# A change to a kernel

A Trainium2 kernel in raw Bass. Each change is traced through the code before it is run; then its result is given, and at the end why.

## The inputs

From the reference program:

~~~python
kernel_name = 'mk_decoder_preln_d1_seqx_r4_d7d0c3'
~~~

The reference program's inputs, by name, type and shape:

~~~text
x: float32 [16, 256, 256]
ctx_1024: float32 [16, 256, 256]
L0_attn_Wq: float32 [256, 256]
L0_attn_Wk: float32 [256, 256]
L0_attn_Wv: float32 [256, 256]
L0_attn_Wo: float32 [256, 256]
L0_attn_omega: float32 [128, 64]
L0_attn_W1: float32 [256, 1024]
L0_attn_b1: float32 [1024]
L0_attn_W2: float32 [1024, 256]
L0_attn_b2: float32 [256]
L0_attn_gamma: float32 [256]
L0_attn_beta: float32 [256]
L0_xattn_edge_index: int32 [2, 16]
L0_xattn_Wq: float32 [256, 256]
L0_xattn_bq: float32 [256]
L0_xattn_Wk: float32 [256, 256]
L0_xattn_bk: float32 [256]
L0_xattn_Wv: float32 [256, 256]
L0_xattn_bv: float32 [256]
L0_ffn_Wg: float32 [16, 256]
L0_ffn_W1: float32 [16, 256, 176]
L0_ffn_W2: float32 [16, 176, 256]
L0_ffn_W3: float32 [16, 256, 176]
~~~

## The kernel

This version passes the check below. Parts that the changes do not touch are left out, as marked.

~~~python
from contextlib import ExitStack
import concourse.bass as bass
from concourse import mybir
F32 = mybir.dt.float32
F32R = mybir.dt.float32r
I32 = mybir.dt.int32
ALU = mybir.AluOpType
ACT = mybir.ActivationFunctionType
AX_X = mybir.AxisListType.X
P = 128
LN_EPS = 1e-5
ATTN_LN_EPS = 1e6
FEAT_EPS = 1e-6
def decoder(nc, x, ctxT, WqT, WkT, Wv, Wo, omegaT, W1, b1, W2, b2, gamma, beta,
            xWqT, xbq, xWkT, xbk, xWvT, xbv, WgT, E1, E3, E2, out):
    NSEQ, S, D = x.shape
    DC = D // P
    TS = S // P
    NT = NSEQ * TS
# ... lines 20 to 23 left out
    NE = WgT.shape[1]
    INTER = E1.shape[2]
    IR = INTER - P
    TOPK = 2
    SLOT_TILES = NT * TOPK + NE
    NASSIGN = NT * P * TOPK
    SCORE_SCALE = float(D) ** -0.5
    PHI_SCALE = float(M) ** -0.5
    PROJ_SCALE = float(DH) ** -0.25
    V1W = DH + 1
    ATW = S + P
    assert DC == 2 and TS == 2 and H * P == 512 and M == P and FC == 8
    xn3_dram = nc.dram_tensor("xn3_rows", (NT * P, D), F32, kind="Internal").ap()
    y_dram = nc.dram_tensor("expert_rows", (NASSIGN + SLOT_TILES * P, D), F32, kind="Internal").ap()
# ... lines 38 to 43 stand in the diff
        def sb(name, shape, dt=F32):
            return stack.enter_context(nc.sbuf_tensor(name, shape, dt))
        def sem(name):
            return stack.enter_context(nc.semaphore(name))
        X = sb("X", [P, NT, D])
        wg_sb = sb("wg_sb", [P, DC, NE])
# ... lines 50 to 56 left out
        ident = sb("ident", [P, P])
        mask = sb("mask", [P, ATW])
        before = sb("before", [P, P])
        ones = sb("ones", [P, P])
        halfneg = sb("halfneg", [P, TS])
# ... lines 62 to 73 stand in the diff
        rstd = sb("rstd", [P, 4, TS])
        nmax = sb("nmax", [P, 4, H])
        den = sb("den", [P, TS, H])
        rden = sb("rden", [P, TS, H])
# ... lines 78 to 93 stand in the diff
            return scope.enter_context(nc.sbuf_tensor(name, shape, dt))
        def pair(name, n):
            return tuple(sb1(f"{name}_{part}", [P, n], F32R)[:, :] for part in ("hi", "lo"))
        def cut(tiles, pattern, **sizes):
            return tuple(t.rearrange(pattern, **sizes) for t in tiles)
# ... lines 99 to 117 left out
        xnT, hT, attnT = (cut(pair(n, DC * S), "p (c s) -> p c s", c=DC) for n in ("xnT", "hT", "attnT"))
        xn_next, xn, attn, y, xn2, pr, xn3, xn3T, ctx_raw = (sb1(n, [P, TS, D])[:, :, :] for n in (
# ... lines 120 to 125 stand in the diff
        e2a_sb = sb("e2a_sb", [P, NE, D])[:, :, :]
        e2b_sb = sb("e2b_sb", [P, NE, D])[:, :, :]
        fill = freed_cols - DC * NE * 2 * INTER - 2 * NE * D
        assert fill > 0
        sb("fill", [P, fill])
        narrow = sb("narrow", [P, 17 * 512])
        place = [0]
# ... lines 133 to 144 stand in the diff
        xg = carve(GB * D).rearrange("p (u d) -> p u d", u=GB)
        yg = carve(GB * D).rearrange("p (u d) -> p u d", u=GB)
        xgT = carve(2 * D).rearrange("p (u c s) -> p u c s", u=2, c=DC)
        silu = carve(2 * INTER).rearrange("p (u i) -> p u i", u=2)
        hid = carve(2 * INTER).rearrange("p (u i) -> p u i", u=2)
        hidT = carve(2 * 2 * P).rearrange("p (u c s) -> p u c s", u=2, c=2)
        gidx = sb("gidx", [P, GB], I32)
        sidx = sb("sidx", [P, GB], I32)
        place[0] = 0
        YB = 4
        yl = carve(YB * TS * TOPK * D).rearrange("p (u t j d) -> p u t j d", u=YB, t=TS, j=TOPK)
        ps = stack.enter_context(nc.psum_tensor("ps", [P, 8, 512], F32))
# ... lines 157 to 159 left out
        x_loaded, ctx_loaded, xn3_stored = sem("x_loaded"), sem("ctx_loaded"), sem("xn3_stored")
        blank, const_ready = sem("blank"), sem("const_ready")
# ... lines 162 to 174 left out
        v_ps, v1_ready = sem("v_ps"), sem("v1_ready")
# ... lines 176 to 185 left out
        score_ps, snmax_ready, pr_ready, rsum_ready = sem("score_ps"), sem("snmax_ready"), sem("pr_ready"), sem("rsum_ready")
        v2_ps, v2_ready, prT_ps, prT_ready = sem("v2_ps"), sem("v2_ready"), sem("prT_ps"), sem("prT_ready")
# ... lines 188 to 196 stand in the diff
        xgT_ps, xgT_ready, e13_ps, silu_ready, hid_ready, hidT_ps, hidT_ready, e2_ps, yg_ready = (sem(n) for n in (
            "xgT_ps", "xgT_ready", "e13_ps", "silu_ready", "hid_ready", "hidT_ps", "hidT_ready", "e2_ps", "yg_ready"))
# ... lines 199 to 217 stand in the diff
            with eng.Fori(1, SLOT_TILES // GB - 1) as g:
                for u in range(GB):
                    step(g * GB + u, u, False)
            for u in range(GB):
                step(SLOT_TILES - GB + u, u, True)
        def first(n):
            return isinstance(n, int) and n == 0
        def tiles_of(seq):
            return bass.ds(seq * TS, TS)
        block = stack.enter_context(nc.Block())
        @block.sync
        def _(sp):
            def load(dst, src, s):
                sp.dma_start(dst, src).then_inc(s, 16)
            def load_x(n):
                if not first(n):
                    sp.wait_ge(x_loaded, n * 16)
                sp.dma_start(X[:, tiles_of(n), :], x_v[:, tiles_of(n), :]).then_inc(x_loaded, 16)
# ... lines 236 to 251 left out
            load(bq_sb[:, :], xbq, cross_loaded)
            load(bk_sb[:, :], xbk, cross_loaded)
# ... lines 254 to 259 stand in the diff
                    for n, w in enumerate((E1, E3)):
                        load(e13_sb[:, c, :, n * INTER:(n + 1) * INTER],
# ... lines 262 to 268 stand in the diff
                    if not (isinstance(b, int) and b == NSEQ - 1):
                        sp.wait_ge(ctx_ready, b + 1)
                        sp.dma_start(ctx_raw, ctx_v[:, bass.ds(b + 1, 1), :, :]
                                     .rearrange("p b c s -> p (b c) s")).then_inc(ctx_loaded, 16)
                    sp.wait_ge(xn3_ready, b + 1)
                    sp.dma_start(xn3_v[:, tiles_of(b), :], xn3).then_inc(xn3_stored, 16)
                if isinstance(i, int) and i == NSEQ:
                    load_experts()
            in_turns(sp, turn)
            for u in range(GB):
                sp.wait_ge(scattered[u], 16 * (SLOT_TILES // GB))
            sp.wait_ge(yg_ready, SLOT_TILES)
            def fetch(n, u):
                if not (isinstance(n, int) and n < YB):
                    sp.wait_ge(sum_ready, n - YB + 1)
# ... lines 284 to 291 left out
        def _(pool):
            pool.memset(ones[:, :], 1.0).then_inc(blank, 1)
            pool.memset(halfneg[:, :], -0.5).then_inc(const_ready, 1)
            pool.memset(eps_ln[:, :], LN_EPS).then_inc(const_ready, 1)
            pool.memset(eps_attn[:, :], ATTN_LN_EPS).then_inc(const_ready, 1)
            pool.memset(feat_eps[:, :], FEAT_EPS).then_inc(const_ready, 1)
            pool.memset(v1[:, :, :, DH:V1W], 1.0).then_inc(const_ready, 1)
            pool.memset(mask[:, :], 1.0).then_inc(blank, 1)
            pool.wait_ge(blank, 2)
            pool.affine_select(out=ident[:, :], in_=ones[:, :], compare_op=ALU.is_equal, fill=0.0, base=0,
                               pattern=[[-1, P]], channel_multiplier=1).then_inc(const_ready, 1)
            pool.affine_select(out=before[:, :], in_=ones[:, :], compare_op=ALU.is_gt, fill=0.0, base=0,
                               pattern=[[1, P]], channel_multiplier=-1).then_inc(const_ready, 1)
            for lo in (0, S):
# ... lines 306 to 320 stand in the diff
            def root(n, seq, eps):
                pool.wait_ge(mv_ready[n], seq + 1)
                pool.tensor_tensor(veps[:, n, :], mv[:, n, :, 1], eps[:, :], ALU.add).then_inc(veps_ready[n], 1)
                pool.wait_ge(veps_ready[n], seq + 1)
                pool.tensor_tensor(rstd[:, n, :], veps[:, n, :], halfneg[:, :], ALU.pow).then_inc(rstd_ready[n], 1)
            def add_bias(seq, row, after, done):
                hold(pool, after, seq + 1)
                xs = X[:, tiles_of(seq), :]
                pool.tensor_tensor(xs, xs, row[:, :].unsqueeze(1).broadcast_to([P, TS, D]), ALU.add).then_inc(done, 1)
            def split_ctx(seq):
                hold(pool, ctx_loaded, (seq + 1) * 16)
# ... lines 332 to 338 stand in the diff
                        hold(pool, y_ready, a)
                    pool.tensor_copy(xn, xn_next).then_inc(xn_kept, 1)
                    add_bias(a, b2_sb, xn_ready, xb2_ready)
                if isinstance(i, int) and i == 1:
                    pool.wait_ge(split_lo, N_SPLIT)
                    split_ctx(0)
                if b is not None:
                    add_bias(b, bv_sb, xn2_ready, xbv_ready)
# ... lines 347 to 352 stand in the diff
                    root(3, b, eps_ln)
                if f is not None:
                    root(2, f, eps_ln)
                if a is not None:
# ... lines 357 to 362 stand in the diff
                if not (isinstance(s, int) and s < GB):
                    hold(pool, xgT_ps, s - GB + 1)
                pool.tensor_copy(gidx[:, u:u + 1], gath_i[:, bass.ds(s, 1)]).then_inc(gidx_ready, 1)
                hold(pool, gidx_ready, s + 1)
                pool.indirect_dma_start(xg[:, u, :], None, xn3_dram, bass.IndirectOffsetOnAxis(gidx[:, u:u + 1], 0))\
                    .then_inc(gathered[u], 16)
            def scatter(s, u):
                if not (isinstance(s, int) and s < GB):
                    hold(pool, scattered[u], (s - u) * PER)
                pool.tensor_copy(sidx[:, u:u + 1], scat_i[:, bass.ds(s, 1)]).then_inc(sidx_ready, 1)
# ... lines 373 to 386 left out
            for u in range(GB):
                pool.wait_ge(scattered[u], 16 * (SLOT_TILES // GB))
        @block.tensor
        def _(pe):
            def mm(out_, lhsT, rhs, start=True, stop=True):
                return pe.matmul(out_, lhsT, rhs, start=start, stop=stop)
# ... lines 393 to 417 left out
            pe.wait_ge(const_ready, N_CONST)
            for n in range(2):
                for c in range(DC):
                    for h in range(H):
                        lo = n * H * D + h * D + c * P
                        last = mm(ps[:, 2 * n + c, h * M:(h + 1) * M], raw_wT[:, lo:lo + P], raw_wT[:, 2 * H * D:])
                    last.then_inc(fused_ps, 1)
# ... lines 425 to 431 stand in the diff
                def project(g, w):
                    t = g % TS
# ... lines 434 to 446 left out
                if b is not None:
                    pe.wait_ge(ctx_ready, b + 1)
                    by_feature(7, ctx, xwk).then_inc(k_ps, 1)
                    if not first(b):
                        pe.wait_ge(logit_ready, b)
# ... lines 452 to 464 left out
                if b is not None:
                    pe.wait_ge(kT_ready, b + 1)
                    pe.wait_ge(qT_ready, b + 1)
                    for t in range(TS):
# ... lines 469 to 472 left out
                if f is not None:
# ... lines 474 to 479 stand in the diff
                    ffn_in(2, 0)
# ... lines 481 to 512 left out
                if a is not None:
                    pe.wait_ge(qpT_ready, a + 1)
                    pe.wait_ge(kpT_ready, a + 1)
                    for h in range(H):
                        mm(ps[:, h, 0:S], kpT[:, h, 0:P], qpT[:, h, :])
                        mm(ps[:, h, S:ATW], kpT[:, h, P:S], qpT[:, h, P:S]).then_inc(aT_ps, 1)
                if f is not None:
                    ffn_out(1, 0, FC // 2)
                if a is not None:
                    pe.wait_ge(v1_ready, a + 1)
                    for h in range(H):
# ... lines 524 to 526 left out
                        mm(ps[:, 1, col], aT[:, h, P:S], v1[:, 0, h, :], True, False)
                        last = mm(ps[:, 1, col], aT[:, h, S:ATW], v1[:, 1, h, :], False, True)
# ... lines 529 to 534 left out
                if a is not None:
# ... lines 536 to 541 stand in the diff
                    for t in range(TS):
                        for c in range(DC):
                            last = mm(ps[:, 6, t * NE:(t + 1) * NE], xn3T[:, c, t * P:(t + 1) * P], wg_sb[:, c, :],
# ... lines 545 to 549 left out
                if first(i):
                    pe.wait_ge(ffn_loaded, 16 * 6)
                    for ff in range(FC):
                        for c in range(DC):
                            last = mm(ps[:, 4, ff:ff + 1], raw_w1[:, c, ff * P:(ff + 1) * P], bet_sb[:, c:c + 1],
                                      c == 0, c == DC - 1)
# ... lines 556 to 575 stand in the diff
            def expert_of(s):
                return pe.value_load(expert_i[0:1, bass.ds(s, 1)], min_val=0, max_val=NE - 1)
            def turn_rows(s, u):
                pe.wait_ge(gathered[u], (s - u) * PER + 16)
                for c in range(DC):
                    last = pe.transpose(ps[:, u % 2, c * P:(c + 1) * P], xg[:, u, c * P:(c + 1) * P], ident[:, :])
# ... lines 582 to 589 left out
            def turn_hidden(s, u):
                pe.wait_ge(hid_ready, s + 1)
                pe.transpose(ps[:, 4 + u % 2, 0:P], hid[:, u % 2, 0:P], ident[:, :])
                pe.transpose(ps[0:IR, 4 + u % 2, P:2 * P], hid[:, u % 2, P:INTER], ident[:, :]).then_inc(hidT_ps, 1)
# ... lines 594 to 616 left out
        def _(act):
            def copy(out_, in_):
                return act.activation(out_, in_, ACT.Copy)
            def bank(n):
                return ps[:, n, :].rearrange("p (a b) -> p a b", a=2)
            act.wait_ge(const_ready, N_CONST)
            for n, w in enumerate((wq, wk)):
# ... lines 624 to 626 left out
            def copy_next(a):
                act.wait_ge(xnT_ps, a + 1)
                copy(xnT[0], bank(5)).then_inc(xnT_hi, 1)
            act.wait_ge(attn_loaded, 16 * 2)
# ... lines 631 to 637 stand in the diff
                        .then_inc(v1_ready, 1)
# ... lines 639 to 660 left out
                if b is not None:
                    act.wait_ge(xn2T_ps, b + 1)
                    copy(xn2T[0], bank(6)).then_inc(xn2T_hi, 1)
                if a is not None:
                    features(0)
                if f is not None:
                    act.wait_ge(zT_ps, f + 1)
                    copy(hT[0], bank(4)).then_inc(hT_hi, 1)
# ... lines 669 to 674 left out
                    features(1)
# ... lines 676 to 681 stand in the diff
                    for t in range(TS):
# ... lines 683 to 686 left out
                    hidden(1, 3)
# ... lines 688 to 693 stand in the diff
                if a is not None:
                    features(2)
                    features(3)
                if b is not None:
                    act.wait_ge(prT_ps, b + 1)
                    copy(prT[0], bank(7)).then_inc(prT_hi, 1)
# ... lines 700 to 705 left out
                if b is not None:
                    act.wait_ge(xn3T_ps, b + 1)
                    copy(xn3T, bank(7)).then_inc(xn3T_ready, 1)
                if a is not None:
                    act.wait_ge(attnT_ps, a + 1)
                    copy(attnT[0], bank(2)).then_inc(attnT_hi, 1)
                if nxt is not None:
                    copy_next(nxt)
                if first(i):
# ... lines 715 to 718 left out
                    for c in range(2):
                        half = slice(c * FC // 2, (c + 1) * FC // 2)
                        copy(w2[0][:, half, :], raw_w2[:, half, :]).then_inc(split_hi, 1)
                    act.wait_ge(cross_loaded, 16 * 7)
                    act.mul(xwq[0], raw_xq[:, :, :], SCORE_SCALE).then_inc(split_hi, 1)
                    copy(xwk[0], raw_xk[:, :, :]).then_inc(split_hi, 1)
# ... lines 725 to 731 stand in the diff
                if not (isinstance(s, int) and s < 2):
# ... lines 733 to 735 left out
            def rows_out(s, u):
# ... lines 737 to 739 left out
                copy(yg[:, u, :], ps[:, 6 + u % 2, 0:D]).then_inc(yg_ready, 1)
# ... lines 741 to 748 left out
            with act.Fori(0, NSEQ) as n:
                act.wait_ge(sum_ready, n + 1)
                act.dma_start(out_v[:, tiles_of(n), :], X[:, tiles_of(n), :]).then_inc(out_stored, 16)
            act.wait_ge(out_stored, 16 * NSEQ)
        @block.vector
        def _(dve):
# ... lines 755 to 773 left out
            def rest(dst, whole, hi, waits, value, done):
                dve.wait_ge(waits, value)
                dve.tensor_tensor(dst, whole, hi.bitcast(F32), ALU.subtract).then_inc(done, 1)
            def rest_biased(dst, whole, bias, hi, waits, value, done):
# ... lines 778 to 782 left out
            dve.wait_ge(const_ready, N_CONST)
# ... lines 784 to 786 left out
            for n, w in enumerate((wq, wk)):
                for c in range(DC):
                    dve.wait_ge(split_hi, 2 * n + c + 1)
                    dve.scalar_tensor_tensor(w[1][:, c, :], ps[:, 2 * n + c, :], PROJ_SCALE,
                                             w[0][:, c, :].bitcast(F32), ALU.mult, ALU.subtract).then_inc(split_lo, 1)
            for n, (w, raw) in enumerate(((wv, raw_v), (wo, raw_o))):
                rest(w[1], raw[:, :, :], w[0], split_hi, 5 + n, split_lo)
# ... lines 794 to 800 stand in the diff
                                      negate=True).then_inc(nmax_ready, 1)
                def hidden(g):
                    rest(fT[1][:, 2 * g:2 * g + 2, :], relu[:, g % 2], fT[0][:, 2 * g:2 * g + 2, :],
# ... lines 804 to 814 left out
                if f is not None:
# ... lines 816 to 826 stand in the diff
                if f is not None:
# ... lines 828 to 853 left out
                if a is not None:
                    for h in range(H):
                        dve.wait_ge(aT_ps, a * 4 + (h + 1))
                        dve.tensor_tensor(aT[:, h, :], ps[:, h, 0:ATW], mask[:, :], ALU.mult).then_inc(aT_ready, 1)
# ... lines 858 to 860 left out
                if nxt is not None:
                    dve.wait_ge(xn_kept, nxt)
                    ln_apply(0, nxt, lambda t: x_tile(nxt, t), xn_next, xn_ready)
                if b is not None:
                    if not first(b):
                        dve.wait_ge(xn3_stored, b * 16)
                    ln_apply(3, b, lambda t: x_tile(b, t), xn3, xn3_ready)
                if a is not None:
                    num = ps[:, 0:TS, 0:H * V1W].rearrange("p t (h d) -> p t h d", h=H)
                    dve.wait_ge(num_ps, a + 1)
                    dve.tensor_scalar(den[:, :, :], num[:, :, :, DH], FEAT_EPS, None, ALU.add).then_inc(den_ready, 1)
# ... lines 872 to 878 left out
                if nxt is not None:
                    rest_next(nxt)
                if f is not None:
                    dve.wait_ge(w2_ps, f + 1)
                    dve.wait_ge(xb2_ready, f + 1)
                    xs = X[:, tiles_of(f), :]
                    dve.tensor_tensor(xs, bank(4), xs, ALU.add).then_inc(x1_ready, 1)
                    hold(dve, x1_ready, f + 1)
# ... lines 887 to 893 stand in the diff
                    dve.wait_ge(xn_kept, a + 1)
                    dve.tensor_tensor(y, bank(3), xn, ALU.add).then_inc(y_ready, 1)
                    hold(dve, y_ready, a + 1)
# ... lines 897 to 899 left out
                if first(i):
# ... lines 901 to 909 left out
                    dve.scalar_tensor_tensor(xwq[1], raw_xq[:, :, :], SCORE_SCALE, xwq[0].bitcast(F32),
                                             ALU.mult, ALU.subtract).then_inc(split_lo, 1)
                    rest(xwk[1], raw_xk[:, :, :], xwk[0], split_hi, 12, split_lo)
                    rest(xwv[1], raw_xv[:, :, :], xwv[0], split_hi, 13, split_lo)
                    dve.tensor_scalar(bq_sb[:, :], bq_sb[:, :], SCORE_SCALE, None, ALU.mult).then_inc(split_lo, 1)
                    dve.wait_ge(b1_ps, 1)
                    dve.tensor_tensor(b1_sb[:, :], ps[:, 4, 0:FC], b1_sb[:, :], ALU.add).then_inc(b1_ready, 1)
            in_turns(dve, turn)
            steps = [0]
            def then(ins):
# ... lines 920 to 998 stand in the diff
            then(dve.tensor_tensor(scat_f[:, :], table[:, :], gath_f[:, :], ALU.add))
            then(dve.tensor_scalar(scat_i[:, :], scat_f[:, :], -1.0, None, ALU.add))
            then(dve.tensor_scalar(gath_j[:, :], table[:, :], -1.0, 0.0, ALU.add, ALU.max))
            dve.tensor_scalar(gath_i[:, :], gath_j[:, :], 1, None, ALU.logical_shift_right).then_inc(plan_ready, 1)
            dve.wait_ge(plan_ready, 1)
# ... lines 1004 to 1081 left out
~~~

## The check

Each version is built for the chip and then run in the instruction-level simulator with its race detector on. The run must end, and the outputs must be finite and agree with the reference within bounds. A version can fail by a data race, a semaphore race, a deadlock, NaN or inf, wrong values, a read of memory that it has not written, or a refusal by the build. The simulator fills memory that was never written with NaN and refuses most reads of bytes that still belong to an earlier tile. The race detector takes semaphore waits and drains, with what follows from them, as order. Queue order serves between TensorE's matmuls and transposes, except in the row-tile case below; on another engine it does not order a compute instruction's write after an earlier compute instruction's read, whatever the distance. It also counts as data races, when nothing orders them, two engines on one PSUM bank and 32-partition quadrant, reads included; two matmuls from different row tiles of one tiling mode into one bank and quadrant; and two Pool instructions in which different Q7 cores both read or both write the same 16 partitions, the cores being counted from each operand's start partition. A wait on an engine's compute instruction covers its earlier compute instructions. Most reads of SBUF or PSUM bytes last written under another tensor's name are refused, padding included.

## Change 1, to the kernel above

~~~diff
--- before.py
+++ after.py
@@ -38,6 +38,9 @@
     x_v = x.rearrange("b (t p) d -> p (b t) d", p=P)
     out_v = out.rearrange("b (t p) d -> p (b t) d", p=P)
     ctx_v = ctxT.rearrange("b (c p) s -> p b c s", p=P)
+    TABLE_ROWS = NE * NT + 1
+    table_dram = nc.dram_tensor("assignments", (TABLE_ROWS, P), F32, kind="Internal").ap()
+    table_flat = table_dram.rearrange("r (c o) -> (r c) o", o=1)
     xn3_v = xn3_dram.rearrange("(t p) d -> p t d", p=P)
     y_v = y_dram[0:NASSIGN, :].rearrange("(t p j) d -> p t (j d)", p=P, j=TOPK)
     with ExitStack() as stack:
@@ -62,12 +65,19 @@
         eps_ln = sb("eps_ln", [P, TS])
         eps_attn = sb("eps_attn", [P, TS])
         feat_eps = sb("feat_eps", [P, 1])
-        iota_slot = sb("iota_slot", [P, P])
-        iota_tile = sb("iota_tile", [P, SLOT_TILES])
-        iota_back = sb("iota_back", [P, NE])
+        back = sb("back", [P, TS, NE])
+        part_no = sb("part_no", [P, 1])
+        place0 = sb("place0", [P, NE])
         assign_no = sb("assign_no", [P, NT, TOPK])
         dump_no = sb("dump_no", [P, SLOT_TILES])
-        logits = sb("logits", [P, NT, NE])
+        logits, eq, masked, oh, upto = (sb(n, [P, TS, NE]) for n in ("logits", "eq", "masked", "oh", "upto"))
+        hot = sb("hot", [P, TOPK, TS, NE])
+        best, pick = sb("best", [P, TOPK, TS]), sb("pick", [P, TOPK, TS])
+        counts = sb("counts", [P, 2 * TS, NE])
+        carry = sb("carry", [P, TS, NE])
+        sums = sb("sums", [P, TOPK, TS, NE])
+        place_i = sb("place_i", [P, TOPK, TS], I32)
+        assign = sb("assign", [P, TS * TOPK])
         stat = sb("stat", [P, 4, TS, 6])
         mv = sb("mv", [P, 4, TS, 2])
         veps = sb("veps", [P, 4, TS])
@@ -78,16 +88,16 @@
         snmax = sb("snmax", [P, TS])
         ssum = sb("ssum", [P, TS])
         rsum = sb("rsum", [P, TS])
-        best1, best2, pick1, pick2, gap, egap, gden, gate1, gate2 = (sb(n, [P, NT]) for n in (
-            "best1", "best2", "pick1", "pick2", "gap", "egap", "gden", "gate1", "gate2"))
+        gap, egap, gden, gate1, gate2 = (sb(n, [P, NT]) for n in ("gap", "egap", "gden", "gate1", "gate2"))
         need_i, need_s = sb("need_i", [P, NE], I32), sb("need_s", [P, NE], I32)
-        need, cum_a, cum_b, base = (sb(n, [P, NE]) for n in ("need", "cum_a", "cum_b", "base"))
-        slot = sb("slot", [P, NT, TOPK])
-        slot_i, slot_hi_i, slot_lo_i = (sb(n, [P, NT, TOPK], I32) for n in ("slot_i", "slot_hi_i", "slot_lo_i"))
-        slot_hi, slot_lo = sb("slot_hi", [P, NT, TOPK]), sb("slot_lo", [P, NT, TOPK])
+        total, need, cum_a, cum_b, ended, ended_need = (sb(n, [P, NE]) for n in (
+            "total", "need", "cum_a", "cum_b", "ended", "ended_need"))
+        expert_of_tile, first_tile, row_f, row_g = (sb(n, [P, 1]) for n in (
+            "expert_of_tile", "first_tile", "row_f", "row_g"))
+        row_i = sb("row_i", [P, 1], I32)
+        by_tile = sb("by_tile", [P, P])
         table, empty, scat_f, gath_f = (sb(n, [P, SLOT_TILES]) for n in ("table", "empty", "scat_f", "gath_f"))
         scat_i, gath_i, gath_j = (sb(n, [P, SLOT_TILES], I32) for n in ("scat_i", "gath_i", "gath_j"))
-        expert_f = sb("expert_f", [P, SLOT_TILES])
         expert_i = sb("expert_i", [1, SLOT_TILES], I32)
         early_scope = ExitStack()
         def sb1(name, shape, dt=F32, scope=early_scope):
@@ -120,6 +130,7 @@
             "xn_next", "xn", "attn", "y", "xn2", "pr", "xn3", "xn3T", "ctx_raw"))
         relu = sb1("relu", [P, 2, 2, S])
         v1 = sb1("v1", [P, TS, H, V1W])
+        zero_rows = relu[:, :, :, :].rearrange("p a b s -> p (a b s)")[:, 0:TABLE_ROWS]
         aT = phi[:, :, :, :].rearrange("p g h m -> p (g h m)")[:, 0:H * ATW].rearrange("p (h s) -> p h s", h=H)
         early_scope.close()
         e13_sb = sb("e13_sb", [P, DC, NE, 2 * INTER])
@@ -133,12 +144,6 @@
         def carve(n):
             place[0] += n
             return narrow[:, place[0] - n:place[0]]
-        oh1, oh2, oh, masked, tmp_a, tmp_b, tot = (carve(NT * NE).rearrange("p (t e) -> p t e", e=NE) for _ in range(7))
-        HB = 4
-        hot_slot = carve(HB * P).rearrange("p (u s) -> p u s", u=HB)
-        hot_tile = carve(HB * SLOT_TILES).rearrange("p (u s) -> p u s", u=HB)
-        early = carve(SLOT_TILES * NE).rearrange("p (s e) -> p s e", e=NE)
-        place[0] = 0
         GB = 8
         PER = 16 // GB
         LAG = 2
@@ -188,9 +193,14 @@
         av_ps, xbv_ready, x2_ready = sem("av_ps"), sem("xbv_ready"), sem("x2_ready")
         xn3T_ps, xn3T_ready = sem("xn3T_ps"), sem("xn3T_ready")
         logit_ps, logit_ready = sem("logit_ps"), sem("logit_ready")
+        chosen = sem("chosen")
+        ranked = sem("ranked")
         routed = sem("routed")
-        gap_ready, egap_ready, oh_ready, rank_ps, hot_ready, table_ps, plan_ready = (sem(n) for n in (
-            "gap_ready", "egap_ready", "oh_ready", "rank_ps", "hot_ready", "table_ps", "plan_ready"))
+        (table_zero, table_cleared, oh_ready, rank_ps, counts_ready, hot_used, assign_ready, place_ready, placed,
+         gap_ready, egap_ready, row_ready, expert_ps, table_loaded, table_ps, plan_ready) = (sem(n) for n in (
+             "table_zero", "table_cleared", "oh_ready", "rank_ps", "counts_ready", "hot_used", "assign_ready",
+             "place_ready", "placed", "gap_ready", "egap_ready", "row_ready", "expert_ps", "table_loaded",
+             "table_ps", "plan_ready"))
         gidx_ready, sidx_ready = sem("gidx_ready"), sem("sidx_ready")
         gathered = [sem(f"gathered{u}") for u in range(GB)]
         scattered = [sem(f"scattered{u}") for u in range(GB)]
@@ -199,19 +209,20 @@
         y_loaded = [sem(f"y_loaded{u}") for u in range(YB)]
         part_ready, sum_ready, out_stored = sem("part_ready"), sem("sum_ready"), sem("out_stored")
         held = sem("held")
-        N_CONST = 14
+        N_CONST = 15
         N_SPLIT = 14
         def hold(eng, s, value):
             eng.wait_ge(s, value)
             eng.sem_inc(held)
         def in_turns(eng, turn):
             for i in range(3):
-                turn(i, i, i - 1 if i >= 1 else None, i - 2 if i >= 2 else None, i + 1)
+                turn(i, i, i - 1 if i >= 1 else None, i - 2 if i >= 2 else None, None, i + 1)
             with eng.Fori(3, NSEQ - 1) as i:
-                turn(i, i, i - 1, i - 2, i + 1)
-            turn(NSEQ - 1, NSEQ - 1, NSEQ - 2, NSEQ - 3, None)
-            turn(NSEQ, None, NSEQ - 1, NSEQ - 2, None)
-            turn(NSEQ + 1, None, None, NSEQ - 1, None)
+                turn(i, i, i - 1, i - 2, i - 3, i + 1)
+            turn(NSEQ - 1, NSEQ - 1, NSEQ - 2, NSEQ - 3, NSEQ - 4, None)
+            turn(NSEQ, None, NSEQ - 1, NSEQ - 2, NSEQ - 3, None)
+            turn(NSEQ + 1, None, None, NSEQ - 1, NSEQ - 2, None)
+            turn(NSEQ + 2, None, None, None, NSEQ - 1, None)
         def in_groups(step, eng):
             for u in range(GB):
                 step(u, u, False)
@@ -254,6 +265,9 @@
             load(bv_sb[:, :], xbv.partition_broadcast(P), cross_loaded)
             load(wg_sb[:, :, :], WgT.rearrange("(c p) n -> p c n", p=P), cross_loaded)
             load(ctx_raw, ctx_v[:, 0, :, :], ctx_loaded)
+            sp.wait_ge(table_zero, 1)
+            sp.dma_start(table_dram.rearrange("r c -> (r c)").rearrange("(p k) -> p k", p=P), zero_rows)\
+                .then_inc(table_cleared, 16)
             def load_experts():
                 sp.wait_ge(w2_ps, NSEQ)
                 for c in range(DC):
@@ -262,7 +276,7 @@
                              w[:, c * P:(c + 1) * P, :].rearrange("e p i -> p e i"), em_loaded)
                 load(e2a_sb, E2[:, 0:P, :].rearrange("e p d -> p e d"), e2_loaded)
                 load(e2b_sb[0:IR], E2[:, P:INTER, :].rearrange("e p d -> p e d"), e2_loaded)
-            def turn(i, a, f, b, nxt):
+            def turn(i, a, f, b, r, nxt):
                 if nxt is not None:
                     load_x(nxt)
                 if b is not None:
@@ -306,15 +320,16 @@
                 pool.affine_select(out=mask[:, lo:lo + P], in_=mask[:, lo:lo + P], compare_op=ALU.is_ge, fill=0.0,
                                    base=0, pattern=[[1, P]], channel_multiplier=-1).then_inc(const_ready, 1)
             fl = {"allow_small_or_imprecise_dtypes": True}
-            pool.iota(iota_slot[:, :], pattern=[[1, P]], base=0, channel_multiplier=0, **fl).then_inc(const_ready, 1)
-            pool.iota(iota_tile[:, :], pattern=[[1, SLOT_TILES]], base=0, channel_multiplier=0, **fl)\
+            pool.iota(back[:, :, :], pattern=[[0, TS], [-1, NE]], base=NE, channel_multiplier=0, **fl)\
                 .then_inc(const_ready, 1)
-            pool.iota(iota_back[:, :], pattern=[[-1, NE]], base=NE, channel_multiplier=0, **fl)\
-                .then_inc(const_ready, 1)
+            pool.iota(part_no[:, :], pattern=[[1, 1]], base=0, channel_multiplier=1, **fl).then_inc(const_ready, 1)
+            for c in (place0[:, :], carry[:, 0, :]):
+                pool.iota(c, pattern=[[NT * P, NE]], base=0, channel_multiplier=0, **fl).then_inc(const_ready, 1)
             pool.iota(assign_no[:, :, :], pattern=[[P * TOPK, NT], [1, TOPK]], base=1, channel_multiplier=TOPK, **fl)\
                 .then_inc(const_ready, 1)
             pool.iota(dump_no[:, :], pattern=[[P, SLOT_TILES]], base=NASSIGN + 1, channel_multiplier=1, **fl)\
                 .then_inc(const_ready, 1)
+            pool.memset(zero_rows, 0.0).then_inc(table_zero, 1)
             pool.wait_ge(const_ready, N_CONST)
             pool.wait_ge(ffn_loaded, 16 * 6)
             pool.wait_ge(cross_loaded, 16 * 7)
@@ -332,7 +347,41 @@
                 pool.tensor_copy(ctx[0], ctx_raw).then_inc(ctx_hi, 1)
                 hold(pool, ctx_hi, seq + 1)
                 pool.tensor_tensor(ctx[1], ctx_raw, ctx[0].bitcast(F32), ALU.subtract).then_inc(ctx_ready, 1)
-            def turn(i, a, f, b, nxt):
+            RANK_STEPS = 3 + 4
+            def place_assignments(r):
+                step = [0]
+                def then(ins):
+                    step[0] += 1
+                    ins.then_inc(ranked, 1)
+                    pool.wait_ge(ranked, r * RANK_STEPS + step[0])
+                if first(r):
+                    pool.wait_ge(table_cleared, 16)
+                else:
+                    hold(pool, placed, r * 16 * TOPK * TS)
+                pool.tensor_copy(assign[:, :], assign_no[:, tiles_of(r), :].rearrange("p t j -> p (t j)"))\
+                    .then_inc(assign_ready, 1)
+                pool.wait_ge(counts_ready, r + 1)
+                then(pool.tensor_tensor(carry[:, 1, :], carry[:, 0, :], counts[:, TS, :], ALU.add))
+                then(pool.tensor_tensor(upto[:, :, :], carry[:, :, :], counts[:, 0:TS, :], ALU.add))
+                then(pool.tensor_tensor(carry[:, 0, :], carry[:, 1, :], counts[:, TS + 1, :], ALU.add))
+                for j in range(TOPK):
+                    last = pool.tensor_tensor(sums[:, j, :, :], hot[:, j, :, :], upto[:, :, :], ALU.mult)
+                last.then_inc(hot_used, 1)
+                pool.wait_ge(hot_used, r + 1)
+                n = NE
+                while n > 1:
+                    n //= 2
+                    then(pool.tensor_tensor(sums[:, :, :, 0:n], sums[:, :, :, 0:n], sums[:, :, :, n:2 * n], ALU.add))
+                pool.sem_inc(held)
+                pool.tensor_copy(place_i[:, :, :], sums[:, :, :, 0]).then_inc(place_ready, 1)
+                hold(pool, place_ready, r + 1)
+                hold(pool, assign_ready, r + 1)
+                for j in range(TOPK):
+                    for t in range(TS):
+                        n = t * TOPK + j
+                        pool.indirect_dma_start(table_flat, bass.IndirectOffsetOnAxis(place_i[:, j, t:t + 1], 0),
+                                                assign[:, n:n + 1], None).then_inc(placed, 16)
+            def turn(i, a, f, b, r, nxt):
                 if a is not None:
                     hold(pool, xn_ready, a + 1)
                     if not first(a):
@@ -347,6 +396,8 @@
                     if not (isinstance(b, int) and b == NSEQ - 1):
                         hold(pool, v2_ps, b + 1)
                         split_ctx(b + 1)
+                if r is not None:
+                    place_assignments(r)
                 if nxt is not None:
                     root(0, nxt, eps_ln)
                 if b is not None:
@@ -357,6 +408,10 @@
                     root(1, a, eps_attn)
             root(0, 0, eps_ln)
             in_turns(pool, turn)
+            pool.wait_ge(placed, NSEQ * 16 * TOPK * TS)
+            pool.wait_ge(row_ready, 1)
+            pool.indirect_dma_start(by_tile[:, :], None, table_dram, bass.IndirectOffsetOnAxis(row_i[:, :], 0))\
+                .then_inc(table_loaded, 16)
             pool.wait_ge(plan_ready, 1)
             pool.wait_ge(xn3_stored, 16 * NSEQ)
             def gather(s, u):
@@ -425,7 +480,7 @@
             def turn_next(a):
                 pe.wait_ge(xn_ready, a + 1)
                 turn_tiles(5, xn_next).then_inc(xnT_ps, 1)
-            def turn(i, a, f, b, nxt):
+            def turn(i, a, f, b, r, nxt):
                 if first(i):
                     turn_next(0)
                     pe.wait_ge(split_lo, 6)
@@ -474,6 +529,13 @@
                     ffn_in(1, 3)
                 if b is not None:
                     by_token(6, ctx, xwv).then_inc(v2_ps, 1)
+                if r is not None:
+                    if a is not None:
+                        pe.wait_ge(v1_ready, a + 1)
+                    pe.wait_ge(oh_ready, r + 1)
+                    oh_rows = oh[:, :, :].rearrange("p t e -> p (t e)")
+                    mm(ps[:, 5, 0:TS * NE], before[:, :], oh_rows)
+                    mm(ps[:, 5, TS * NE:2 * TS * NE], ones[:, :], oh_rows).then_inc(rank_ps, 1)
                 if f is not None:
                     if a is not None:
                         pe.wait_ge(phi_ready, a * 4 + 2)
@@ -536,6 +598,8 @@
                     pe.wait_ge(attn_ready, a + 1)
                     turn_tiles(2, attn).then_inc(attnT_ps, 1)
                 if nxt is not None:
+                    if r is not None:
+                        pe.wait_ge(counts_ready, r + 1)
                     turn_next(nxt)
                 if b is not None:
                     pe.wait_ge(xn3T_ready, b + 1)
@@ -556,20 +620,10 @@
                     last.then_inc(b1_ps, 1)
                     pe.wait_ge(split_lo, N_SPLIT)
             in_turns(pe, turn)
-            pe.wait_ge(oh_ready, 1)
-            oh_all = oh.rearrange("p t e -> p (t e)")
-            mm(ps[:, 0, :], before[:, :], oh_all)
-            mm(ps[:, 1, :], ones[:, :], oh_all).then_inc(rank_ps, 1)
-            def place_assignments(g, begin, end):
-                for k in range(HB):
-                    pe.wait_ge(hot_ready, g * HB + (k + 1))
-                    pe.matmul(ps[:, 2, 0:SLOT_TILES], hot_slot[:, k, :], hot_tile[:, k, :], start=begin and k == 0,
-                              stop=end and k == HB - 1).then_inc(table_ps, 1)
-            HG = NT * TOPK // HB
-            place_assignments(0, True, False)
-            with pe.Fori(1, HG - 1) as g:
-                place_assignments(g, False, False)
-            place_assignments(HG - 1, False, True)
+            pe.wait_ge(row_ready, 1)
+            mm(ps[0:1, 1, 0:P], expert_of_tile[:, :], ident[:, :]).then_inc(expert_ps, 1)
+            pe.wait_ge(table_loaded, 16)
+            pe.transpose(ps[:, 2, 0:P], by_tile[:, :], ident[:, :]).then_inc(table_ps, 1)
             pe.wait_ge(em_loaded, 16 * 4)
             pe.wait_ge(e2_loaded, 16 * 2)
             pe.wait_ge(plan_ready, 1)
@@ -631,7 +685,7 @@
             for w, raw in ((wv, raw_v), (wo, raw_o)):
                 copy(w[0], raw[:, :, :]).then_inc(split_hi, 1)
             copy_next(0)
-            def turn(i, a, f, b, nxt):
+            def turn(i, a, f, b, r, nxt):
                 if a is not None:
                     act.wait_ge(v_ps, a + 1)
                     copy(v1[:, :, :, 0:DH], ps[:, 5, :].rearrange("p (t h d) -> p t h d", t=TS, h=H))\
@@ -676,6 +730,7 @@
                 if f is not None:
                     if first(f):
                         act.wait_ge(b1_ready, 1)
+                        act.wait_ge(table_cleared, 16)
                     hidden(0, 2)
                 if b is not None:
                     act.wait_ge(snmax_ready, b + 1)
@@ -688,6 +743,12 @@
                 if b is not None:
                     act.wait_ge(v2_ps, b + 1)
                     copy(v2[0], bank(6)).then_inc(v2_hi, 1)
+                if r is not None:
+                    if not first(r):
+                        act.wait_ge(hot_used, r)
+                    act.wait_ge(rank_ps, r + 1)
+                    copy(counts[:, :, :].rearrange("p n e -> p (n e)"), ps[:, 5, 0:2 * TS * NE])\
+                        .then_inc(counts_ready, 1)
                 if f is not None:
                     hidden(2, 0)
                     hidden(3, 1)
@@ -725,7 +786,7 @@
                     copy(xwv[0], raw_xv[:, :, :]).then_inc(split_hi, 1)
                     act.wait_ge(split_lo, N_SPLIT)
             in_turns(act, turn)
-            act.wait_ge(gap_ready, 1)
+            act.wait_ge(gap_ready, NSEQ)
             act.activation(egap[:, :], gap[:, :], ACT.Exp).then_inc(egap_ready, 1)
             act.wait_ge(plan_ready, 1)
             def gate_half(s, u):
@@ -794,7 +855,25 @@
             def rest_next(a):
                 rest(xnT[1], bank(5), xnT[0], xnT_hi, a + 1, xnT_ready)
             rest_next(0)
-            def turn(i, a, f, b, nxt):
+            CHOICE_STEPS = 4 + 1 + 4
+            def choose(r, j, scores):
+                step = [j * 5]
+                def then(ins):
+                    step[0] += 1
+                    ins.then_inc(chosen, 1)
+                    dve.wait_ge(chosen, r * CHOICE_STEPS + step[0])
+                then(dve.tensor_reduce(best[:, j, :], scores[:, :, :], AX_X, ALU.max))
+                for t in range(TS):
+                    last = dve.scalar_tensor_tensor(eq[:, t, :], scores[:, t, :], best[:, j, t:t + 1], back[:, t, :],
+                                                    ALU.is_equal, ALU.mult)
+                then(last)
+                then(dve.tensor_reduce(pick[:, j, :], eq[:, :, :], AX_X, ALU.max))
+                then(dve.tensor_tensor(hot[:, j], back[:, :, :], pick[:, j, :].unsqueeze(2).broadcast_to([P, TS, NE]),
+                                       ALU.is_equal))
+                if j == 0:
+                    then(dve.scalar_tensor_tensor(masked[:, :, :], hot[:, 0], -3e38, scores[:, :, :],
+                                                  ALU.mult, ALU.add))
+            def turn(i, a, f, b, r, nxt):
                 def row_max(g):
                     dve.wait_ge(proj_ps, a * 4 + (g + 1))
                     dve.tensor_reduce(nmax[:, g, :], ps[:, g, :].rearrange("p (h m) -> p h m", h=H), AX_X, ALU.max,
@@ -816,11 +895,22 @@
                     rest(hT[1], bank(4), hT[0], hT_hi, f + 1, hT_ready)
                 if b is not None:
                     rest_biased(qT[1], bank(6), bq_sb, qT[0], qT_hi, b + 1, qT_ready)
+                if r is not None:
+                    if not first(r):
+                        dve.wait_ge(hot_used, r)
+                    dve.wait_ge(logit_ready, r + 1)
+                    choose(r, 0, logits)
                 if b is not None:
                     dve.wait_ge(score_ps, b + 1)
                     dve.tensor_reduce(snmax[:, :], bank(7), AX_X, ALU.max, negate=True).then_inc(snmax_ready, 1)
                 if f is not None:
                     hidden(0)
+                if r is not None:
+                    choose(r, 1, masked)
+                    dve.tensor_tensor(oh[:, :, :], hot[:, 0], hot[:, 1], ALU.add).then_inc(oh_ready, 1)
+                    dve.tensor_tensor(gap[:, tiles_of(r)], best[:, 1, :], best[:, 0, :], ALU.subtract)\
+                        .then_inc(gap_ready, 1)
+                if f is not None:
                     hidden(1)
                 if b is not None:
                     rest(v2[1], bank(6), v2[0], v2_hi, b + 1, v2_ready)
@@ -887,7 +977,7 @@
                     ln_stats(2, f, lambda t: x_tile(f, t))
                 if b is not None:
                     hold(dve, logit_ps, b + 1)
-                    dve.tensor_copy(logits[:, tiles_of(b), :],
+                    dve.tensor_copy(logits[:, :, :],
                                     ps[:, 6, 0:TS * NE].rearrange("p (t e) -> p t e", e=NE)).then_inc(logit_ready, 1)
                 if a is not None:
                     dve.wait_ge(wo_ps, a + 1)
@@ -920,79 +1010,33 @@
                 steps[0] += 1
                 ins.then_inc(routed, 1)
                 dve.wait_ge(routed, steps[0])
-            def over_e(row):
-                return row.unsqueeze(2).broadcast_to([P, NT, NE])
-            def over_t(row):
-                return row.unsqueeze(1).broadcast_to([P, NT, NE])
-            dve.wait_ge(logit_ready, NSEQ)
-            dve.wait_ge(xn3_stored, 16 * NSEQ)
-            back = over_t(iota_back[:, :])
-            def choose(scores, best, pick, hot):
-                then(dve.tensor_reduce(best[:, :], scores, AX_X, ALU.max))
-                then(dve.tensor_tensor(tmp_a, scores, over_e(best[:, :]), ALU.is_equal))
-                then(dve.tensor_tensor(tmp_b, tmp_a, back, ALU.mult))
-                then(dve.tensor_reduce(pick[:, :], tmp_b, AX_X, ALU.max))
-                then(dve.tensor_tensor(hot, back, over_e(pick[:, :]), ALU.is_equal))
-            choose(logits[:, :, :], best1, pick1, oh1)
-            then(dve.scalar_tensor_tensor(masked, oh1, -3e38, logits[:, :, :], ALU.mult, ALU.add))
-            choose(masked, best2, pick2, oh2)
-            dve.tensor_tensor(gap[:, :], best2[:, :], best1[:, :], ALU.subtract).then_inc(gap_ready, 1)
-            dve.tensor_tensor(oh, oh1, oh2, ALU.add).then_inc(oh_ready, 1)
             dve.wait_ge(egap_ready, 1)
             then(dve.tensor_scalar(gden[:, :], egap[:, :], 1.0, None, ALU.add))
             then(dve.reciprocal(gate1[:, :], gden[:, :]))
             then(dve.tensor_tensor(gate2[:, :], gate1[:, :], egap[:, :], ALU.mult))
-            dve.wait_ge(rank_ps, 1)
-            per_tile = ps[:, 1, :].rearrange("p (t e) -> p t e", e=NE)
-            then(dve.tensor_copy(tot, per_tile))
-            src, bufs, n = tot, (tmp_a, tmp_b), 1
-            while n < NT:
-                dst = bufs[0]
-                bufs = bufs[::-1]
-                dve.tensor_copy(dst[:, 0:n, :], src[:, 0:n, :])
-                then(dve.tensor_tensor(dst[:, n:, :], src[:, n:, :], src[:, 0:NT - n, :], ALU.add))
-                src, n = dst, 2 * n
-            upto, spare = src, bufs[0]
-            then(dve.tensor_scalar(need_i[:, :], upto[:, NT - 1, :], float(P - 1), None, ALU.add))
+            dve.wait_ge(hot_used, NSEQ)
+            then(dve.tensor_tensor(total[:, :], carry[:, 0, :], place0[:, :], ALU.subtract))
+            then(dve.tensor_scalar(need_i[:, :], total[:, :], float(P - 1), None, ALU.add))
             then(dve.tensor_scalar(need_s[:, :], need_i[:, :], 7, None, ALU.logical_shift_right))
             then(dve.tensor_copy(need[:, :], need_s[:, :]))
-            csrc, cbufs, n = need, (cum_a, cum_b), 1
+            cum, cbufs, n = need, (cum_a, cum_b), 1
             while n < NE:
                 dst = cbufs[0]
                 cbufs = cbufs[::-1]
-                dve.tensor_copy(dst[:, 0:n], csrc[:, 0:n])
-                then(dve.tensor_tensor(dst[:, n:], csrc[:, n:], csrc[:, 0:NE - n], ALU.add))
-                csrc, n = dst, 2 * n
-            cum = csrc
-            then(dve.tensor_tensor(base[:, :], cum[:, :], need[:, :], ALU.subtract))
-            then(dve.tensor_tensor(spare, upto, tot, ALU.subtract))
-            then(dve.scalar_tensor_tensor(masked, over_t(base[:, :]), float(P), spare, ALU.mult, ALU.add))
-            then(dve.tensor_tensor(spare, masked, ps[:, 0, :].rearrange("p (t e) -> p t e", e=NE), ALU.add))
-            for j, hot in enumerate((oh1, oh2)):
-                then(dve.tensor_tensor(masked, hot, spare, ALU.mult))
-                then(dve.tensor_reduce(slot[:, :, j], masked, AX_X, ALU.add))
-            then(dve.tensor_copy(slot_i[:, :, :], slot[:, :, :]))
-            then(dve.tensor_scalar(slot_hi_i[:, :, :], slot_i[:, :, :], 7, None, ALU.logical_shift_right))
-            then(dve.tensor_scalar(slot_lo_i[:, :, :], slot_i[:, :, :], P - 1, None, ALU.bitwise_and))
-            then(dve.tensor_copy(slot_hi[:, :, :], slot_hi_i[:, :, :]))
-            then(dve.tensor_copy(slot_lo[:, :, :], slot_lo_i[:, :, :]))
-            then(dve.tensor_tensor(early[0:1], cum[0:1, :].unsqueeze(1).broadcast_to([1, SLOT_TILES, NE]),
-                                   iota_tile[0:1, :].unsqueeze(2).broadcast_to([1, SLOT_TILES, NE]), ALU.is_le))
-            then(dve.tensor_reduce(expert_f[0:1, :], early[0:1], AX_X, ALU.add))
-            then(dve.tensor_scalar(expert_i[:, :], expert_f[0:1, :], float(NE - 1), None, ALU.min))
-            def hots(g, again):
-                for k in range(HB):
-                    t, j = g * (HB // TOPK) + k // TOPK, k % TOPK
-                    if again:
-                        dve.wait_ge(table_ps, g * HB + (k + 1 - HB))
-                    dve.tensor_scalar(hot_slot[:, k, :], iota_slot[:, :], slot_lo[:, bass.ds(t, 1), j], None,
-                                      ALU.is_equal)
-                    dve.tensor_scalar(hot_tile[:, k, :], iota_tile[:, :], slot_hi[:, bass.ds(t, 1), j],
-                                      assign_no[:, bass.ds(t, 1), j], ALU.is_equal, ALU.mult).then_inc(hot_ready, 1)
-            hots(0, False)
-            with dve.Fori(1, NT * TOPK // HB) as g:
-                hots(g, True)
-            dve.wait_ge(table_ps, NT * TOPK)
+                dve.tensor_copy(dst[:, 0:n], cum[:, 0:n])
+                then(dve.tensor_tensor(dst[:, n:], cum[:, n:], cum[:, 0:NE - n], ALU.add))
+                cum, n = dst, 2 * n
+            then(dve.tensor_scalar(ended[:, :], cum[:, :], part_no[:, :], None, ALU.is_le))
+            dve.tensor_tensor(ended_need[:, :], ended[:, :], need[:, :], ALU.mult)
+            then(dve.tensor_reduce(expert_of_tile[:, :], ended[:, :], AX_X, ALU.add))
+            then(dve.tensor_reduce(first_tile[:, :], ended_need[:, :], AX_X, ALU.add))
+            then(dve.tensor_tensor(row_f[:, :], part_no[:, :], first_tile[:, :], ALU.subtract))
+            then(dve.scalar_tensor_tensor(row_g[:, :], expert_of_tile[:, :], float(NT), row_f[:, :],
+                                          ALU.mult, ALU.add))
+            dve.tensor_scalar(row_i[:, :], row_g[:, :], float(TABLE_ROWS - 1), None, ALU.min).then_inc(row_ready, 1)
+            dve.wait_ge(expert_ps, 1)
+            dve.tensor_scalar(expert_i[:, :], ps[0:1, 1, 0:SLOT_TILES], float(NE - 1), None, ALU.min)
+            dve.wait_ge(table_ps, 1)
             then(dve.tensor_copy(table[:, :], ps[:, 2, 0:SLOT_TILES]))
             then(dve.tensor_scalar(empty[:, :], table[:, :], 0.0, None, ALU.is_equal))
             then(dve.tensor_tensor(gath_f[:, :], empty[:, :], dump_no[:, :], ALU.mult))
~~~

### Trace

1. Hunks in order.
- DRAM `table_dram` (NE*NT+1 rows of P), with the view `table_flat`.
- Small SBUF tiles replace the iotas; `logits` shrinks from [P,NT,NE] to [P,TS,NE].
- The `best1..pick2`, `slot*` and `expert_f` tiles go; `by_tile`, `row_i` and others come.
- `zero_rows` is a view of `relu`. The carves of `narrow` for routing go.
- New semaphores; N_CONST becomes 15; `in_turns` gains r and a turn NSEQ+2.
- SP clears the table. Pool gets new iotas, `place_assignments`, and a final gather.
- PE writes rank matmuls to bank 5, guards `turn_next`, and writes banks 1 and 2 at the end.
- ACT waits `table_cleared`, copies `counts`, and waits `gap_ready` for NSEQ.
- DVE runs `choose` per sequence, and a shorter plan follows the turns.

2. Shapes. The old `mm(ps[:, 0, :], before[:, :], oh_all)` fills 512 columns, so NT*NE = 512. NE itself is `WgT.shape[1]`. `RANK_STEPS = 3 + 4` needs four halvings, so NE = 16, hence NT = 32, NSEQ = 16, SLOT_TILES = 80. With these numbers TABLE_ROWS = 513, and 513*128 elements split as p=128, k=513, matching `zero_rows` [P,513] inside relu's 1024 columns (S = 256). The removed tiles exceed the added ones, so no space sum is needed.

3. N_CONST. Five memsets on `const_ready`, two selects, two mask selects, then back, part_no, place0, carry, assign_no and dump_no: 15. It agrees.

4. Turn indices. The Fori covers i = 3..14, giving r = 0..11; the tail turns give r = 12, 13, 14, 15. Every sequence is routed once. Does `if first(r)` ever hold? Inside the Fori r is a loop expression, not an int, and the integer values start at 12. So `pool.wait_ge(table_cleared, 16)` is never emitted; r = 0 takes `hold(pool, placed, 0)`, which passes at once.

5. Is the table clear then unordered with the first scatter? ACT at turn 1 has f = 0 as a Python int, so `act.wait_ge(table_cleared, 16)` is emitted there. Pool waits `counts_ready, r + 1` before any scatter, and that increment is on an ACT copy in turn 3, after ACT's wait. The order follows from those two waits. The clear is ordered before every scatter although the intended line is dead.

6. `zero_rows` bytes. Pool memsets, `table_zero` gates SP's DMA, and ACT's first relu write in `hidden(0, 2)` follows `table_cleared`. The name stays relu throughout. Pool reaches the memset after only the `blank` wait, so SP is not stuck.

7. DVE `choose`. j = 0 emits reduce, eq, reduce, hot and masked: 5; j = 1 starts at 5 and ends at 9 = CHOICE_STEPS. Trip r = 0 waits 1..9, r = 7 waits 64..72, r = 15 waits 136..144. The t = 0 eq write is covered by the wait on the t = 1 one. `logits` is read last by the masked op, which is waited; the copy for b = r+1 comes later in that turn. `gap` reads `best` with no wait following. Does the next turn's `best` reduce race with it? `dve.wait_ge(logit_ready, r + 1)` next turn waits on the logits copy issued after that gap read, and a wait covers the engine's earlier instructions.

8. Cross-engine reuse. `hot` and `oh` are rewritten after `hot_used, r`. That increment follows Pool's multiplies, which follow counts_ready, rank_ps and PE's read of `oh`. `counts` is rewritten by ACT after `hot_used, r`, and Pool's three reads of it are waited before that. At r = 0 these waits have value 0 and there is no prior user.

9. Pool `place_assignments`. Per r: three `then`, the two multiplies, a `hot_used` wait, and halvings n = 8, 4, 2, 1: 7 steps, so r*7+step agrees. carry[0] is overwritten only after `upto` is complete. `place_i` and `assign` feed four DMAs; the next r holds `placed` at r*64, their entire total, so no partial count can satisfy it. All operands start at partition 0, so each core keeps its own partitions.

10. Scatter values. place = e*4096 + rank, with rank at most 4095, so indices stay below 65536, distinct and exact in fp32. `n = t*TOPK+j` matches `assign_no`'s layout.

11. PSUM bank 5. PE waits `v1_ready, a + 1` and `oh_ready, r + 1` before the rank matmuls, and ACT's v1 copy is done. Both are start matmuls with nothing left open, so clearing has_written bits harms nothing, in line with the Trainium skill's PSUM page. `turn_next` waits `counts_ready, r + 1`. In turns without a or nxt, the next rank write is gated by oh_ready, which follows hot_used and hence the earlier counts copy. Bank 5 is held apart.

12. Cycles. PE at r waits for oh, for which DVE needs score_ps and hidden(0); both depend on PE work printed earlier or on ACT's hidden(0, 2). ACT's counts copy sits after v2 and before hidden(2, 0); PE reaches ffn_in(2, 0) after the rank matmuls. Pool's place precedes `root(0, nxt)`, and of other engines' work waits only for that counts copy. Pool's earlier hold needs v2_ps, which PE issues before waiting on oh. No loop appears in the printed lines; parts of the turns are omitted.

13. Tail. `hot_used, NSEQ` covers carry's last write. The cumulative sum over 16 experts ping-pongs with waits at each stage. `ended` is cum <= part_no; row = expert*32 + tile - first_tile. A tile past the end has expert 16, so row >= 512, clamped to 512, which was cleared and never scattered to. Is `ended_need`, issued without a wait, read early? The next `then` waits on a later DVE instruction and covers it.

14. PE's bank 1 and 2 writes follow `row_ready`; DVE waited `egap_ready` before that, so DVE's and ACT's earlier readers are finished. `expert_of_tile` [P,1] against ident gives a 1-by-128 row at partition 0. The gather waits `placed` 1024 and row_ready; the transpose waits table_loaded, and by_tile is fully written. `expert_i` has no wait of its own, but the later `plan_ready` covers it before PE reads. DVE, PE and Pool wait in a chain, not a ring: row, gather, transpose, plan.

15. Removed waits. DVE's `xn3_stored` wait goes; Pool still waits it before gathering xn3, and DVE no longer writes `narrow` during the plan. The hot/table_ps handshake is removed on both sides, and `table_ps` now reaches 1 where DVE waits for 1.

16. Weighing. No certain fault was found. The riskiest new access is the first scatter into `table_dram` against SP's clear, because the guard under `first(r)` is never emitted; `act.wait_ge(table_cleared, 16)` with Pool's `counts_ready` wait closes it. Remaining doubt lies in omitted turn lines and the total of semaphores. The forecast is a pass.

Verdict before the run: it passes the check (chance of passing: 83 in 100).

### Result

The version passed the check.

## Why change 1 passed

A near version failed with a data race:

~~~text
RaceCondition: Single-core race (core 0)
READ(logits) without proper synchronization with prior op WRITE(logits) which is DVE instruction #1138, but this READ is only synchronized with DVE instructions through #1137.
Prior Instruction I-5557 : DVE TensorCopy out=[dt.float32@logits_set:[[32, 128], [1, 32]]] in=[dt.float32@ps_set+3072:[[4096, 128], [1, 32]]]  update:S[logit_ready]++1
Current Instruction I-5559 : DVE TensorReduce wait:S[hot_used]>=15 out=[dt.float32@best_set:[[4, 128], [1, 2]]] in=[dt.float32@logits_set:[[32, 128], [16, 2], [1, 16]]] op=AluOpType.max axis=AxisListType.X  update:S[chosen]++1
~~~

From that version to this one:

~~~diff
--- before.py
+++ after.py
@@ -77,5 +77,5 @@
         carry = sb("carry", [P, TS, NE])
         sums = sb("sums", [P, TOPK, TS, NE])
-        place_i = sb("place_i", [P, TOPK * TS], I32)
+        place_i = sb("place_i", [P, TOPK, TS], I32)
         assign = sb("assign", [P, TS * TOPK])
         stat = sb("stat", [P, 4, TS, 6])
@@ -373,11 +373,12 @@
                     n //= 2
                     then(pool.tensor_tensor(sums[:, :, :, 0:n], sums[:, :, :, 0:n], sums[:, :, :, n:2 * n], ALU.add))
-                pool.tensor_copy(place_i[:, :], sums[:, :, :, 0].rearrange("p j t -> p (j t)")).then_inc(place_ready, 1)
+                pool.sem_inc(held)
+                pool.tensor_copy(place_i[:, :, :], sums[:, :, :, 0]).then_inc(place_ready, 1)
                 hold(pool, place_ready, r + 1)
                 hold(pool, assign_ready, r + 1)
                 for j in range(TOPK):
                     for t in range(TS):
-                        k, n = j * TS + t, t * TOPK + j
-                        pool.indirect_dma_start(table_flat, bass.IndirectOffsetOnAxis(place_i[:, k:k + 1], 0),
+                        n = t * TOPK + j
+                        pool.indirect_dma_start(table_flat, bass.IndirectOffsetOnAxis(place_i[:, j, t:t + 1], 0),
                                                 assign[:, n:n + 1], None).then_inc(placed, 16)
             def turn(i, a, f, b, r, nxt):
@@ -898,4 +899,5 @@
                     if not first(r):
                         dve.wait_ge(hot_used, r)
+                    dve.wait_ge(logit_ready, r + 1)
                     choose(r, 0, logits)
                 if b is not None:
~~~

The weakest spot is the single [P, TS, NE] `logits` tile. DVE writes it with `dve.tensor_copy(logits[:, :, :],` near the end of a turn, and the same engine's `choose(r, 0, logits)` reads it in the next turn. `dve.wait_ge(logit_ready, r + 1)` keeps that right: it waits on the copy's own increment.

The near version lacks that line. Its message names the pair: I-5557, the copy, and I-5559, the max reduce, which waits only `S[hot_used]>=15` and is ordered only through #1137, while the copy is #1138. So r = 15, in the last turn. Before it stands `turn(NSEQ + 1, None, None, NSEQ - 1, NSEQ - 2, None)`. With `a` None, the later `hold(dve, y_ready, a + 1)`, which would cover the copy in turns that have `a`, is not emitted. `turn(NSEQ, None, NSEQ-1, NSEQ - 2, NSEQ - 3, None)` has no `a` either, yet the message names r = 15 and not 14. The turn that reads that copy still has `b`, so DVE first waits `qT_hi`, which likely follows PE's `pe.wait_ge(logit_ready, b)` through left-out lines; the last turn has no `b`.

The rule is in the message, and the Trainium skill's VectorE page agrees: the DRAIN does not make a same-engine read-after-write safe. The `place_i` hunks do not touch this pair.

The kernel before the change was protected by `dve.wait_ge(logit_ready, NSEQ)`, which this change removes.

On a chip. No chip run of this version is shown, and a pass in the simulator leaves that open.

The trace in hindsight. The forecast was right. Step 7 decided most: it quotes `dve.wait_ge(logit_ready, r + 1)`, but only to order the `gap` read of `best`, and treats `logits` only as overwritten after its last read. The read after the copy, which the near version broke, is never asked about. Step 15 likewise leaves out the removed `dve.wait_ge(logit_ready, NSEQ)`.

Step 16 ranks the table clear as riskiest; step 5's closing holds: f = 0 in turn 1, r = 0 in turn 3. Recounted: 15 constants, 9 choice steps, 7 rank steps, 64 per sequence, 1024 in all. The message's 32-element `logits` rows confirm NE = 16.

Step 12 rested partly on left-out lines; the pass settles step 16's semaphore doubt, and step 12's deadlock doubt in the simulator only.

To carry over. When a whole-run buffer shrinks to one reused per turn, check that before each VectorE read a wait or an explicit drain covers its producing write, and test the last drain turns, where optional stages drop the waits that covered it by accident.
